# A change to a kernel

A Trainium2 kernel in raw Bass for eight cores. Each change is traced through the code before it is run; then its result is given, and at the end why.

## The inputs

From the reference program:

~~~python
kernel_name = 'mk_seq_preln_d1_jaxref_1024_8257ff'
def setup_inputs(seed: int = 0):
    np.random.seed(seed)
    _w = jnp.asarray
    def _L0_attn_setup():
        import jax, jax.numpy as jnp
        import numpy as np
        HEADS = 16
        DIM_HEAD = 64
        B, T, C = (4, 2048, 1024)
        def apply_rope(x):
            d = x.shape[-1]
            seq_len = x.shape[1]
            inv_freq = 1.0 / 10000.0 ** (jnp.arange(0, d, 2, dtype=jnp.float32) / d)
            pos = jnp.arange(seq_len, dtype=jnp.float32)
            ang = pos[:, None] * inv_freq[None, :]
            sin = jnp.sin(ang)[None]
            cos = jnp.cos(ang)[None]
            x1, x2 = (x[..., 0::2], x[..., 1::2])
            rot = jnp.stack([x1 * cos - x2 * sin, x1 * sin + x2 * cos], axis=-1)
            return rot.reshape(x.shape)
        key = jax.random.key(seed)
        ks = jax.random.split(key, 6)
        inner = HEADS * DIM_HEAD
        w = 0.02
        return {'x': jax.random.normal(ks[0], (B, T, C), dtype=jnp.float32), 'Wq': jax.random.normal(ks[1], (C, inner), dtype=jnp.float32) * w, 'Wk': jax.random.normal(ks[2], (C, inner), dtype=jnp.float32) * w, 'Wv': jax.random.normal(ks[3], (C, inner), dtype=jnp.float32) * w, 'Wo': jax.random.normal(ks[4], (inner, C), dtype=jnp.float32) * w, 'bo': jnp.zeros((C,), dtype=jnp.float32)}
    _L0_attn_in = _L0_attn_setup()
    def _L0_ffn_setup():
        import jax, jax.numpy as jnp
        import numpy as np
        DIM = 1024
        def _reference_tuple_inner(x, W_r, W_k, W_v, mu_r, mu_k):
            B, T, C = x.shape
            x_prev = jnp.concatenate([jnp.zeros((B, 1, C), x.dtype), x[:, :-1, :]], axis=1)
            xr = mu_r * x + (1.0 - mu_r) * x_prev
            xk = mu_k * x + (1.0 - mu_k) * x_prev
            r = jax.nn.sigmoid(jnp.einsum('btc,dc->btd', xr, W_r))
            k = jnp.einsum('btc,dc->btd', xk, W_k)
            k_act = jnp.square(jax.nn.relu(k))
            out = r * jnp.einsum('btc,dc->btd', k_act, W_v)
            new_state = x[:, -1, :]
            return (out, new_state)
        key = jax.random.key(seed)
        ks = jax.random.split(key, 6)
        B, T, C = (8, 2048, DIM)
        x = jax.random.normal(ks[0], (B, T, C), dtype=jnp.float32)
        s = 1.0 / np.sqrt(C)
        W_r = jax.random.uniform(ks[1], (C, C), jnp.float32, -s, s)
        W_k = jax.random.uniform(ks[2], (C, C), jnp.float32, -s, s)
        W_v = jax.random.uniform(ks[3], (C, C), jnp.float32, -s, s)
        mu_r = jax.random.uniform(ks[4], (C,), jnp.float32)
        mu_k = jax.random.uniform(ks[5], (C,), jnp.float32)
        return {'x': x, 'W_r': W_r, 'W_k': W_k, 'W_v': W_v, 'mu_r': mu_r, 'mu_k': mu_k}
    _L0_ffn_in = _L0_ffn_setup()
    _d = {
        "L0_attn_x": _L0_attn_in["x"],
        "L0_attn_Wq": _L0_attn_in["Wq"],
        "L0_attn_Wk": _L0_attn_in["Wk"],
        "L0_attn_Wv": _L0_attn_in["Wv"],
        "L0_attn_Wo": _L0_attn_in["Wo"],
        "L0_attn_bo": _L0_attn_in["bo"],
        "L0_ffn_W_r": _L0_ffn_in["W_r"],
        "L0_ffn_W_k": _L0_ffn_in["W_k"],
        "L0_ffn_W_v": _L0_ffn_in["W_v"],
        "L0_ffn_mu_r": _L0_ffn_in["mu_r"],
        "L0_ffn_mu_k": _L0_ffn_in["mu_k"],
    }
    _x0 = _d["L0_attn_x"]
    _d["L0_attn_x"] = jax.random.normal(jax.random.fold_in(jax.random.key(seed), 1), (8, 2048, 1024), dtype=_x0.dtype)
    del _x0
    return _d
~~~

## The kernel

This version passes the check below.

~~~python
import contextlib
import numpy as np
import ml_dtypes
import concourse.bass as bass
import concourse.mybir as mybir
from concourse.bass_utils import run_bass_kernel_spmd
F32 = mybir.dt.float32
BF16 = mybir.dt.bfloat16
AF = mybir.ActivationFunctionType
ALU = mybir.AluOpType
T, C, H, D = 2048, 1024, 16, 64
NP = H // 2
TT = T // 128
CC = C // 128
TCH = T // 512
BF = ml_dtypes.bfloat16
UNITS = [(p, ic) for p in range(NP) for ic in range(TCH)]
STEPS = [(p, ic, k) for p, ic in UNITS for k in range(4 * ic + 3)]
SP = 36
NS = len(STEPS)
U_FIRST = [SP * p + sum(4 * i + 3 for i in range(ic)) for p, ic in UNITS]
U_LAST = [U_FIRST[u] + 4 * ic + 2 for u, (p, ic) in enumerate(UNITS)]
DIAGONAL = [(0,), (1, 3), (2,)]
MASKED = [1, 3, 4]
def blocks(ic, k):
    if k < 3:
        return [(4 * ic + d, 384 if d == 3 else 0, 128 * d) for d in DIAGONAL[k]]
    return [(k - 3, 0, 0)]
def width(k):
    return 256 if k == 2 else 512
TR_AT = {0: (0,), 1: (1, 2)}
TR_AT.update({tt: (tt + 1,) for tt in range(2, TT - 1)})
GROUPS_AT = {4 * (g // 2) + 3 + g % 2: g for g in range(6)}
FILLERS, MATMULS, AFTER = [], [], []
for _p in range(NP):
    own = [("qk", _p, 6), ("qk", _p, 7)]
    ahead = [("qk", _p + 1, g) for g in range(6)]
    if _p < 4:
        late = [("v", 4 * _p + i, 1) for i in range(4)]
        FILLERS.append(own + late[:1] + ahead[:2] + late[1:2] + ahead[2:4] + late[2:3] + ahead[4:] + late[3:])
        MATMULS.append([4, 2, 2] + [4, 2, 2, 2, 2, 2, 2] + [4, 2, 2, 2, 3, 3, 2, 3, 3, 3, 3]
                       + [4, 2, 2, 2, 2, 3, 3, 2, 3, 3, 3, 3, 3, 3, 4])
        AFTER.append({})
    elif _p < NP - 1:
        FILLERS.append(own + ahead)
        MATMULS.append([4, 2, 2] + [3, 1, 1, 1, 1, 1, 0] + [4, 1, 1, 2, 0, 2, 2, 2, 2, 2, 2]
                       + [4, 1, 1, 2, 2, 2, 0, 2, 2, 2, 2, 2, 2, 2, 2])
        AFTER.append({})
    else:
        FILLERS.append(own + [("wo", i // 2, i % 2) for i in range(24)])
        MATMULS.append([4, 2, 2] + [4, 2, 2, 8, 8, 8, 8] + [8, 8, 8, 8, 7, 7, 6, 6, 6, 7, 6]
                       + [6, 6, 7, 6, 5, 5, 6, 5, 5, 6, 5, 5, 6, 5, 5])
        AFTER.append({15: [("t2", 0, 0)], 17: [("t2", 1, 0)], 19: [("t2", 2, 0)], 20: [("t2", 3, 0)]})
    assert sum(MATMULS[_p]) == 8 * len(FILLERS[_p]) and len(MATMULS[_p]) == SP
def pieces(p, s):
    lo = sum(MATMULS[p][:s])
    hi = lo + MATMULS[p][s]
    return [(i, max(lo, 8 * i) - 8 * i, min(hi, 8 * i + 8) - 8 * i) for i in range(lo // 8, (hi + 7) // 8)]
def finished(p, s):
    done = []
    for i, _, m1 in pieces(p, s):
        if m1 == 8:
            done += [FILLERS[p][i]] + AFTER[p].get(i, [])
    return done
SLOTS = [("qk", 0, g) for g in range(6)]
ROTATE_AT = {}
for _n in range(NS):
    for _user in finished(_n // SP, _n % SP):
        SLOTS.append(_user)
        if _user[0] == "qk":
            ROTATE_AT[_n + (7 if (_n + 7) % SP in (3, 9, 20, 35) else 6)] = _user[1:]
DIVIDE_AT = {U_LAST[u] + (1 if ic == 0 else 0): u for u, (p, ic) in enumerate(UNITS)}
SLOT = {user: i for i, user in enumerate(SLOTS)}
GROUPS = [("wo", i) for i in range(8)]
for _c in range(4):
    GROUPS += [(kind, 8 * _c + i) for kind in ("r", "k", "v") for i in range(8)]
def _rope_tables():
    inv = (1.0 / np.power(np.float32(10000.0),
                          np.arange(0, D, 2, dtype=np.float32) / np.float32(D)))
    pos = np.arange(T, dtype=np.float32)
    ang = pos[None, :] * inv[:, None]
    cos32 = np.cos(ang).astype(np.float32)
    sin32 = np.sin(ang).astype(np.float32)
    cos = np.tile(cos32, (4, 1))
    sgn = np.concatenate([-sin32, sin32], axis=0)
    sinp = np.tile(sgn, (2, 1))
    return cos.astype(BF), sinp.astype(BF)
def _build_nc():
    nc = bass.Bass("TRN2", target_bir_lowering=False)
    x_t = nc.dram_tensor("x", [T, C], F32, kind="ExternalInput")
    wq_t = nc.dram_tensor("wq", [NP, 128, C], F32, kind="ExternalInput")
    wk_t = nc.dram_tensor("wk", [NP, 128, C], F32, kind="ExternalInput")
    wv_t = nc.dram_tensor("wv", [2, C, 512], F32, kind="ExternalInput")
    wo_t = nc.dram_tensor("wo", [C, C], F32, kind="ExternalInput")
    bo_t = nc.dram_tensor("bo", [C], F32, kind="ExternalInput")
    wrt_t = nc.dram_tensor("wrt", [C, C], F32, kind="ExternalInput")
    wkt_t = nc.dram_tensor("wkt", [C, C], F32, kind="ExternalInput")
    wvt_t = nc.dram_tensor("wvt", [C, C], F32, kind="ExternalInput")
    mur_t = nc.dram_tensor("mur", [128, 8], F32, kind="ExternalInput")
    muk_t = nc.dram_tensor("muk", [128, 8], F32, kind="ExternalInput")
    out_t = nc.dram_tensor("out", [T, C], F32, kind="ExternalOutput")
    cos_np, sin_np = _rope_tables()
    cos_t = nc.inline_tensor(np.ascontiguousarray(cos_np), name="cost")
    sin_t = nc.inline_tensor(np.ascontiguousarray(sin_np), name="sint")
    id_t = nc.inline_tensor(np.eye(128, dtype=np.float32).astype(BF), name="idt")
    def sb(name, shape, dt, off):
        return nc.alloc_sbuf_tensor_at(name, shape, dt, offset=off)
    idb = sb("idb", [128, 128], BF16, 20480)
    murb = sb("murb", [128, 8], F32, 20736)
    mukb = sb("mukb", [128, 8], F32, 20768)
    st6 = sb("st6", [128, 48], F32, 20800)
    mv = sb("mv", [128, 32], F32, 20992)
    rstd = sb("rstd", [128, 16], F32, 21120)
    nbias = sb("nbias", [128, 16], F32, 21184)
    rcp = sb("rcp", [128, 16], F32, 21248)
    lnv = sb("lnv", [128, 16], F32, 21312)
    epsb = sb("epsb", [128, 1], F32, 21376)
    H1T, VS, QK, ROPE, EX, AO, WO, BO, AXA, SL = (22528, 55296, 88576, 113152, 129536, 141824, 174592,
                                                  190976, 195072, 219648)
    h1t = sb("h1t", [128, 16384], BF16, H1T)
    vsb = sb("vsb", [128, 16 * 1040], BF16, VS)
    kt = [sb(f"kt{b}", [128, 2048], BF16, QK + 12288 * b) for b in range(2)]
    qt = [sb(f"qt{b}", [128, 2048], BF16, QK + 12288 * b + 4096) for b in range(2)]
    cosb = sb("cosb", [128, 2048], BF16, ROPE)
    sinb = sb("sinb", [128, 2048], BF16, ROPE + 4096)
    qraw = [sb(f"qraw{k}", [128, 512], BF16, ROPE + 8192 + 1024 * k if k < 3 else QK + 2048 * k + 2048) for k in range(5)]
    swp = [sb(f"swp{k}", [128, 512], BF16, ROPE + 11264 + 1024 * k if k < 3 else QK + 2048 * k + 3072) for k in range(5)]
    qcos = sb("qcos", [128, 512], BF16, ROPE + 14336)
    er = [sb(f"er{k}", [128, 1024], BF16, EX + 2048 * k) for k in range(4)]
    em = [sb(f"em{k}", [128, 256], BF16, EX + 8192 + 512 * k) for k in range(4)]
    aoi = [sb(f"aoi{k}", [128, 512], BF16, EX + 10240 + 1024 * k) for k in range(2)]
    ao = sb("ao", [128, 16384], BF16, AO)
    wo = sb("wosb", [128, 8192], BF16, WO)
    bob = sb("bob", [128, 1024], F32, BO)
    wk = [sb(f"wk{b}", [128, 1024], BF16, SL + 4096 * b) for b in range(2)]
    wq = [sb(f"wq{b}", [128, 1024], BF16, SL + 4096 * b + 2048) for b in range(2)]
    ax = ([sb(f"ax{i}", [128, 1024], F32, AXA + 4096 * i) for i in range(6)]
          + [sb("ax6", [128, 1024], F32, QK + 20480)]
          + [sb(f"ax{7 + i}", [128, 1024], F32, H1T + 4096 * i) for i in range(4)]
          + [sb(f"ax{11 + i}", [128, 1024], F32, ROPE + 4096 * i) for i in range(4)]
          + [sb("ax15", [128, 1024], F32, QK + 12288)])
    xring = [sb(f"xri{i}", [128, 1024], F32, AO + 4096 * i) for i in range(4)]
    hscr = [sb(f"hs{k}", [128, 1024], BF16, AO + 16384 + 2048 * k) for k in range(3)]
    wv = sb("wvsb", [128, 8192], BF16, WO)
    wr = sb("wrsb", [128, 8192], BF16, H1T + 16384)
    hT = [sb("hta", [128, 8 * 514], BF16, SL), sb("htb", [128, 8 * 514], BF16, AO)]
    xr = sb("xr", [128, 4096], BF16, QK)
    h2m = [sb(f"h2m{k}", [128, 1024], BF16, QK + 8192 + 2048 * k) for k in range(2)]
    wkt = sb("wktsb", [128, 8192], BF16, VS)
    wvt = sb("wvtsb", [128, 8192], BF16, VS + 16384)
    xk = sb("xk", [128, 4096], BF16, EX)
    vtmp = [sb(f"vtmp{k}", [128, 512], F32, EX + 8192 + 2048 * k) for k in range(2)]
    rsb = sb("rsb", [128, 4096], BF16, AO + 8224)
    ka = sb("ka", [128, 4096], BF16, AO + 16416)
    ktmp = [sb(f"ktmp{k}", [128, 512], BF16, AO + 24608 + 1024 * k) for k in range(4)]
    dmix = sb("dmix", [128, 4096], BF16, WO)
    def x_tile(j):
        return ax[j] if j < 7 else xring[(j - 7) % 4]
    psS = [nc.alloc_psum_tensor(f"psS{k}", [128, 1024], F32) for k in range(2)]
    psO = nc.alloc_psum_tensor("psO", [128, 1024], F32)
    psP = [nc.alloc_psum_tensor(f"psP{k}", [128, 512], F32) for k in range(2)]
    def ring6(m):
        m %= 6
        ps = (psS[0], psS[1], psO)[m // 2]
        return ps[:, 512 * (m % 2):512 * (m % 2) + 512]
    def v_dst(tt, half):
        return bass.AP(vsb, 1040 * tt + 520 * half, [[16640, 128], [130, 4], [65, 2], [1, 64]])
    def ring4(i):
        return psS[i // 2 % 2][:, 512 * (i % 2):512 * (i % 2) + 512]
    def h_now(c, cb):
        return hT[c % 2][:, 514 * cb + 2:514 * cb + 514]
    def h_prev(c, cb):
        return hT[c % 2][:, 514 * cb + 1:514 * cb + 513]
    def h_col(t, col):
        return bass.AP(t, col, [[8 * 514, 128], [514, 8], [1, 1]])
    with contextlib.ExitStack() as stack:
        def sem(name):
            return stack.enter_context(nc.semaphore(name))
        s_id, s_rot, s_mu, s_bo = sem("s_id"), sem("s_rot"), sem("s_mu"), sem("s_bo")
        s_x0 = [sem(f"s_x0{i}") for i in range(7)]
        s_xl = [sem(f"s_xl{i}") for i in range(4)]
        s_wv, s_wqk, s_wo, s_wr, s_wkt, s_wvt = ([sem("s_wv0"), sem("s_wv1")], [sem("s_wqk0"), sem("s_wqk1")], sem("s_wo"), sem("s_wr"),
                                                 sem("s_wkt"), sem("s_wvt"))
        s_ao = [sem("s_ao0"), sem("s_ao1")]
        s_swp = [sem(f"s_swp{k}") for k in range(5)]
        s_ax = [sem(f"s_ax{i}") for i in range(TT)]
        s_out = sem("s_out")
        s_ones, s_msk, s_bias, s_add = sem("s_ones"), sem("s_msk"), sem("s_bias"), sem("s_add")
        s_tr, s_vmm, s_pmm, s_sc, s_pv, s_od = (sem("s_tr"), sem("s_vmm"), sem("s_pmm"), sem("s_sc"),
                                                sem("s_pv"), sem("s_od"))
        s_cmm, s_t2 = sem("s_cmm"), sem("s_t2")
        s_ln, s_rs, s_rs2 = sem("s_ln"), sem("s_rs"), sem("s_rs2")
        s_h1, s_tev, s_vev, s_exp = sem("s_h1"), sem("s_tev"), sem("s_vev"), sem("s_exp")
        s_h2, s_t2ev, s_sg, s_rl, s_kr = sem("s_h2"), sem("s_t2ev"), sem("s_sg"), sem("s_rl"), sem("s_kr")
        s_eps, s_nb, s_nb2 = sem("s_eps"), sem("s_nb"), sem("s_nb2")
        s_self, s_mv, s_pev, s_rope, s_on = sem("s_self"), sem("s_mv"), sem("s_pev"), sem("s_rope"), sem("s_on")
        s_res, s_mv2, s_xr, s_xk, s_v1, s_fin = (sem("s_res"), sem("s_mv2"), sem("s_xr"), sem("s_xk"),
                                                 sem("s_v1"), sem("s_fin"))
        s_hc, s_vd, s_df = sem("s_hc"), sem("s_vd"), sem("s_df")
        blk = stack.enter_context(nc.Block())
        def pe(t):
            def transpose_tile(bank, src):
                for k in range(8):
                    ins = t.matmul(bank[:, 64 * k:64 * k + 64].bitcast(BF16), src[:, 128 * k:128 * (k + 1)],
                                   idb[:, :], start=(k == 0), stop=(k == 7), is_transpose=True)
                return ins
            def first_transpose(j):
                t.wait_ge(s_h1, j + 1)
                if j >= 2:
                    t.wait_ge(s_tev, j - 1)
                transpose_tile(psO[:, 512 * (j % 2):512 * (j % 2) + 512], hscr[j % 3]).then_inc(s_tr, 1)
            def slot_bank(i):
                if i >= 2:
                    t.wait_ge(s_pev, i - 1)
                return psP[i % 2]
            def project(p, g, cb0, cb1):
                i = SLOT[("qk", p, g)]
                bank = slot_bank(i) if cb0 == 0 else psP[i % 2]
                w, tch = (wk, wq)[g % 2][p % 2], g // 2
                if g == 0 and cb0 == 0:
                    t.wait_ge(s_wqk[p % 2], 32 * (p // 2 + 1))
                for cb in range(cb0, cb1):
                    ins = t.matmul(bank[:, :], w[:, 128 * cb:128 * cb + 128],
                                   h1t[:, 2048 * cb + 512 * tch:2048 * cb + 512 * tch + 512],
                                   start=(cb == 0), stop=(cb == CC - 1))
                if cb1 == CC:
                    ins.then_inc(s_pmm, 1)
            def value_project(bank, tt, half, cb0, cb1):
                for cb in range(cb0, cb1):
                    ins = t.matmul(bank, h1t[:, 2048 * cb + 128 * tt:2048 * cb + 128 * tt + 128],
                                   wv[:, 1024 * cb + 512 * half:1024 * cb + 512 * half + 512],
                                   start=(cb == 0), stop=(cb == CC - 1))
                return ins
            def out_project(bank, tt, half, cb0, cb1):
                for cb in range(cb0, cb1):
                    ins = t.matmul(bank, ao[:, 2048 * cb + 128 * tt:2048 * cb + 128 * tt + 128],
                                   wo[:, 1024 * cb + 512 * half:1024 * cb + 512 * half + 512],
                                   start=(cb == 0), stop=(cb == CC - 1))
                return ins
            t.wait_ge(s_id, 16)
            for tt in range(TT):
                for j in TR_AT.get(tt, ()):
                    first_transpose(j)
                t.wait_ge(s_tev, tt + 1)
                if tt == 0:
                    t.wait_ge(s_wv[0], 8 * 16)
                if tt >= 4:
                    t.wait_ge((s_vev, s_vd)[tt % 2], tt // 2 - 1)
                value_project(ring4(tt), tt, 0, 0, CC).then_inc(s_vmm, 1)
                if tt in GROUPS_AT:
                    project(0, GROUPS_AT[tt], 0, CC)
            def scores(n):
                p, ic, k = STEPS[n]
                if k == 0:
                    t.wait_ge(s_rope, 8 * p + 2 * ic + 2)
                if n < 2:
                    t.wait_ge(s_vev, 7 + n)
                    t.wait_ge(s_vd, 7 + n)
                else:
                    t.wait_ge(s_exp, n - 1)
                for J, c0, r0 in blocks(ic, k):
                    for h in range(2):
                        ins = t.matmul(psS[n % 2][:, 512 * h + c0:512 * h + c0 + 512 - r0],
                                       kt[p % 2][64 * h:64 * h + 64, 128 * J:128 * J + 128],
                                       qt[p % 2][64 * h:64 * h + 64, 512 * ic + r0:512 * ic + 512],
                                       start=True, stop=True)
                ins.then_inc(s_sc, 1)
            def values(p, J, h, b, weights, first, final):
                return t.matmul(psO[:, 512 * h + 65 * b:512 * h + 65 * b + 65], weights,
                                vsb[:, 1040 * J + 130 * p + 64 * h:1040 * J + 130 * p + 64 * h + 65],
                                start=first, stop=final, skip_group_check=True)
            def masked_values(n):
                p, ic, k = STEPS[n]
                t.wait_ge(s_msk, 4 * (TCH * p + ic) + MASKED[k])
                for d in DIAGONAL[k]:
                    for h in range(2):
                        ins = values(p, 4 * ic + d, h, d, em[d][:, 128 * h:128 * h + 128], False, ic == 0 and d < 3)
                if k == 2 and ic == 0:
                    ins.then_inc(s_od, 1)
                return ins
            def open_values(n):
                p, ic, k = STEPS[n]
                u = TCH * p + ic
                if k == 0 and u >= 1:
                    t.wait_ge(s_on, u)
                final = n == U_LAST[u]
                for h in range(2):
                    for J, c0, r0 in blocks(ic, k):
                        for b in range(r0 // 128 + (1 if k < 3 else 0), 4):
                            e0 = 512 * h + c0 + 128 * b - r0
                            ins = values(p, J, h, b, er[n % 4][:, e0:e0 + 128], k == 0 and b == 1, final)
                return ins
            def filler(p, s):
                for i, m0, m1 in pieces(p, s):
                    kind, a, half = FILLERS[p][i]
                    slot = SLOT[kind, a, half]
                    if kind == "qk":
                        project(a, half, m0, m1)
                    elif kind == "v":
                        bank = slot_bank(slot) if m0 == 0 else psP[slot % 2]
                        if a == 0 and m0 == 0:
                            t.wait_ge(s_wv[1], 8 * 16)
                        ins = value_project(bank[:, :], a, half, m0, m1)
                        if m1 == CC:
                            ins.then_inc(s_pmm, 1)
                    else:
                        bank = slot_bank(slot) if m0 == 0 else psP[slot % 2]
                        if half == 0 and a % 4 == 0 and m0 == 0:
                            t.wait_ge(s_ao[a // 4 % 2], 16 * (15 + a // 8))
                            t.wait_ge(s_wo, 8 * 16)
                        ins = out_project(bank[:, :], a, half, m0, m1)
                        if m1 == CC:
                            ins.then_inc(s_pmm, 1)
                    for other, u, _ in AFTER[p].get(i, []) if m1 == CC else []:
                        bank = slot_bank(SLOT["t2", u, 0])
                        t.wait_ge(s_h2, u + 1)
                        transpose_tile(bank, h2m[u % 2]).then_inc(s_pmm, 1)
            t.wait_ge(s_ones, 1)
            scores(0)
            scores(1)
            for n in range(NS):
                p, ic, k = STEPS[n]
                if n + 2 < NS:
                    scores(n + 2)
                if n == SP * 4:
                    t.wait_ge(s_pev, SLOT["v", 15, 1] + 1)
                if n >= 1 and STEPS[n - 1][2] < 3:
                    masked_values(n - 1)
                if k == 0:
                    filler(p, n - SP * p)
                t.wait_ge(s_exp, n + 1)
                open_values(n).then_inc(s_pv, 1)
                if k != 0:
                    filler(p, n - SP * p)
            t.wait_ge(s_exp, NS)
            for m in range(4):
                out_project(ring6(m), 12 + m // 2, m % 2, 0, CC - 1)
            t.wait_ge(s_ao[1], 16 * 16)
            for m in range(8):
                if m == 4:
                    t.wait_ge(s_on, 32)
                if m >= 6:
                    t.wait_ge(s_res, m - 5)
                out_project(ring6(m), 12 + m // 2, m % 2, CC - 1 if m < 4 else 0, CC).then_inc(s_cmm, 1)
            def second_transpose(a):
                e = a - 4
                t.wait_ge(s_h2, a + 1)
                if e >= 2:
                    t.wait_ge(s_t2ev, e - 1)
                transpose_tile(psP[e % 2], h2m[a % 2]).then_inc(s_t2, 1)
            t.wait_ge(s_wr, 8 * 16)
            for m in range(8, len(GROUPS)):
                kind, i = GROUPS[m]
                c, g = divmod(i, 8)
                before, j = GROUPS[m - 6]
                t.wait_ge({"wo": s_res, "r": s_sg, "k": s_rl, "v": s_v1}[before], j + 1)
                if kind == "r":
                    if g == 0:
                        t.wait_ge(s_xr, 8 * (c + 1))
                    tt, half = divmod(g, 2)
                    for cb in range(CC):
                        ins = t.matmul(ring6(m), xr[:, 512 * cb + 128 * tt:512 * cb + 128 * tt + 128],
                                       wr[:, 1024 * cb + 512 * half:1024 * cb + 512 * half + 512],
                                       start=(cb == 0), stop=(cb == CC - 1))
                elif kind == "k":
                    if g == 0:
                        t.wait_ge(s_xk, 8 * (c + 1))
                        t.wait_ge(s_wkt, 8 * 16)
                    for cb in range(CC):
                        ins = t.matmul(ring6(m), wkt[:, 1024 * cb + 128 * g:1024 * cb + 128 * g + 128],
                                       xk[:, 512 * cb:512 * cb + 512], start=(cb == 0), stop=(cb == CC - 1))
                else:
                    if g == 0:
                        t.wait_ge(s_kr, 8 * c + CC - 1)
                        t.wait_ge(s_wvt, 8 * 16)
                    tt, half = divmod(g, 2)
                    for dk in range(CC - 1 if g < 2 else CC):
                        ins = t.matmul(ring6(m), ka[:, 512 * dk + 128 * tt:512 * dk + 128 * tt + 128],
                                       wvt[:, 1024 * dk + 512 * half:1024 * dk + 512 * half + 512],
                                       start=(dk == 0), stop=(dk == CC - 1))
                    if g == 0:
                        continue
                    if g == 1:
                        t.wait_ge(s_kr, 8 * c + CC)
                        for half in range(2):
                            ins = t.matmul(ring6(m - 1 + half), ka[:, 512 * (CC - 1):512 * (CC - 1) + 128],
                                           wvt[:, 1024 * (CC - 1) + 512 * half:1024 * (CC - 1) + 512 * half + 512],
                                           start=False, stop=True)
                            if half == 0:
                                ins.then_inc(s_cmm, 1)
                ins.then_inc(s_cmm, 1)
                at = m - 8 - 24 * c
                if c == 0 and at in (2, 4, 6, 8):
                    second_transpose(4 + at // 2 - 1)
                if c < 2 and at in (18, 20, 21, 22):
                    second_transpose(4 * c + 8 + (18, 20, 21, 22).index(at))
        def act(a):
            a.dma_start(idb[:, :], id_t.ap()).then_inc(s_id, 16)
            def first_norm(j):
                a.wait_ge(s_nb, j + 1)
                if j >= 3:
                    a.wait_ge(s_tr, j - 2)
                a.activation(hscr[j % 3][:, :], x_tile(j)[:, :], AF.Identity,
                             scale=rstd[:, j:j + 1], bias=nbias[:, j:j + 1]).then_inc(s_h1, 1)
            def first_evacuate(j):
                a.wait_ge(s_tr, j + 1)
                a.copy(bass.AP(h1t, 128 * j, [[16384, 128], [2048, 8], [1, 128]]),
                       psO[:, 512 * (j % 2):512 * (j % 2) + 512].bitcast(BF16).rearrange("p (a b) -> p a b", a=8)
                       ).then_inc(s_tev, 1)
            def deviation(i, n, s_in, got, s_done):
                a.wait_ge(s_in, got)
                a.activation(lnv[:, i:i + n], mv[:, 2 * i + 1:2 * i + 2 * n:2], AF.Ln,
                             bias=epsb[:, 0:1]).then_inc(s_ln, 1)
                made[0] += 1
                a.wait_ge(s_ln, made[0])
                a.activation(rstd[:, i:i + n], lnv[:, i:i + n], AF.Exp, scale=-0.5).then_inc(s_done, 1)
            made = [0]
            a.preload_act_table_set("natural_log_exp_and_others")
            a.wait_ge(s_eps, 1)
            deviation(0, 1, s_mv, 1, s_rs)
            for j in range(2):
                deviation(j + 1, 1, s_mv, j + 2, s_rs)
                first_norm(j)
            def first_row(j):
                first_evacuate(j)
                if j + 3 < TT:
                    deviation(j + 3, 1, s_mv, j + 4, s_rs)
                if j + 2 < TT:
                    first_norm(j + 2)
            for tt in range(TT):
                for j in TR_AT.get(tt, ()):
                    first_row(j)
                if tt == 3:
                    a.dma_start(cosb[:, :], cos_t.ap()).then_inc(s_rot, 16)
                    a.dma_start(sinb[:, :], sin_t.ap()).then_inc(s_rot, 16)
                if tt % 2 == 0:
                    a.wait_ge(s_vmm, tt + 1)
                    a.copy(v_dst(tt, 0), ring4(tt).rearrange("p (a b c) -> p a b c", a=4, b=2)).then_inc(s_vev, 1)
            NORM_AT = (20, 21, 24, 26, 33, 34)
            def second_norm(i):
                a.wait_ge(s_nb2, i // 4 + 1)
                if i < 2:
                    a.wait_ge(s_sc, SP * (NP - 1))
                elif i < 6:
                    a.wait_ge(s_pmm, SLOT[("t2", i - 2, 0)] + 1)
                else:
                    a.wait_ge(s_t2, i - 5)
                a.activation(h2m[i % 2][:, :], ax[i][:, :], AF.Identity,
                             scale=rstd[:, i:i + 1], bias=nbias[:, i:i + 1]).then_inc(s_h2, 1)
            for n, (p, ic, k) in enumerate(STEPS):
                w = width(k)
                a.wait_ge(s_sc, n + 1)
                if n >= 4:
                    a.wait_ge(s_pv, n - 3)
                    pp, pic, pk = STEPS[n - 4]
                    if pk < 3:
                        a.wait_ge(s_msk, 4 * (TCH * pp + pic) + MASKED[pk])
                a.activation(er[n % 4][:, :].rearrange("p (a b) -> p a b", a=2)[:, :, 0:w],
                             psS[n % 2][:, :].rearrange("p (a b) -> p a b", a=2)[:, :, 0:w],
                             AF.Exp, scale=0.125).then_inc(s_exp, 1)
                last = n - SP * (NP - 1)
                if last == 17:
                    deviation(0, 4, s_mv2, 4, s_rs2)
                if last == 28:
                    deviation(4, 4, s_mv2, 8, s_rs2)
                if last in NORM_AT:
                    second_norm(NORM_AT.index(last))
            def second_evacuate(i):
                c, e = i // 4, i - 4
                a.wait_ge(s_t2, e + 1)
                if c >= 2 and i % 4 == 0:
                    a.wait_ge(s_xk, 8 * (c - 1))
                    a.wait_ge(s_hc, c)
                a.copy(bass.AP(hT[c % 2], 2 + 128 * (i % 4), [[8 * 514, 128], [514, 8], [1, 128]]),
                       psP[e % 2][:, :].bitcast(BF16).rearrange("p (a b) -> p a b", a=8)).then_inc(s_t2ev, 1)
            for c in range(4):
                base = 8 + 24 * c
                if c < 3:
                    a.preload_act_table_set("sigmoid_and_others")
                for i in range(8):
                    m = base + i
                    a.wait_ge(s_cmm, m + 1)
                    if c >= 1:
                        a.wait_ge(s_v1, 8 * (c - 1) + i + 1)
                    a.activation(rsb[:, 512 * i:512 * i + 512], ring6(m), AF.Sigmoid).then_inc(s_sg, 1)
                    if c == 0 and i in (2, 4, 6):
                        second_evacuate(4 + i // 2 - 1)
                        if i < 6:
                            second_norm(6 + i // 2 - 1)
                for i in range(8):
                    m = base + 8 + i
                    e = 8 * c + i
                    a.wait_ge(s_cmm, m + 1)
                    if c >= 1 and i == 0:
                        a.wait_ge(s_cmm, base)
                    if e >= 4:
                        a.wait_ge(s_kr, e - 3)
                    a.activation(ktmp[i % 4][:, :], ring6(m), AF.Relu).then_inc(s_rl, 1)
                    a.wait_ge(s_rl, e + 1)
                    a.activation(ka[:, 512 * i:512 * i + 512], ktmp[i % 4][:, :], AF.Square).then_inc(s_kr, 1)
                    if c == 0 and i == 0:
                        second_evacuate(7)
                if c < 2:
                    i = 4 * c + 8
                    a.preload_act_table_set("natural_log_exp_and_others")
                    deviation(i, 4, s_mv2, i + 4, s_rs2)
                    second_norm(i)
                    second_norm(i + 1)
                    second_evacuate(i)
                    second_norm(i + 2)
                    second_evacuate(i + 1)
                    second_norm(i + 3)
                    second_evacuate(i + 2)
                    second_evacuate(i + 3)
        def dve(v):
            count = [0]
            def chain(ins):
                ins.then_inc(s_self, 1)
                count[0] += 1
                v.wait_ge(s_self, count[0])
            def norm_stats(i, src, s_done):
                k = i % 4
                v.bn_stats(st6[:, 12 * k:12 * k + 6], src[:, 0:512]).then_inc(s_self, 1)
                count[0] += 1
                chain(v.bn_stats(st6[:, 12 * k + 6:12 * k + 12], src[:, 512:1024]))
                v.bn_aggr(mv[:, 2 * i:2 * i + 2], st6[:, 12 * k:12 * k + 12]).then_inc(s_done, 1)
            def row_shift(i, n, s_in, got, s_done):
                v.wait_ge(s_in, got)
                v.scalar_tensor_tensor(nbias[:, i:i + n], mv[:, 2 * i:2 * i + 2 * n:2], -1.0, rstd[:, i:i + n],
                                       ALU.mult, ALU.mult).then_inc(s_done, 1)
            def project_evacuate(p, g):
                i = SLOT["qk", p, g]
                v.wait_ge(s_pmm, i + 1)
                v.tensor_copy(qraw[(8 * p + g) % 5][:, :], psP[i % 2][:, :]).then_inc(s_pev, 1)
            def rotate(p, g):
                e = 8 * p + g
                tch = g // 2
                cols = slice(512 * tch, 512 * tch + 512)
                qr, sw = qraw[e % 5], swp[e % 5]
                v.wait_ge(s_pev, SLOT["qk", p, g] + 1)
                if e >= 1:
                    v.wait_ge(s_rope, e)
                v.tensor_mul(qcos[:, :], qr[:, :], cosb[:, cols]).then_inc(s_self, 1)
                count[0] += 1
                v.wait_ge(s_swp[e % 5], 64 * (e // 5 + 1))
                chain(v.tensor_mul(sw[:, :], sw[:, :], sinb[:, cols]))
                v.tensor_add((kt, qt)[g % 2][p % 2][:, cols], qcos[:, :], sw[:, :]).then_inc(s_rope, 1)
            def value_evacuate(tt):
                v.wait_ge(s_vmm, tt + 1)
                v.tensor_copy(v_dst(tt, 0), ring4(tt).rearrange("p (a b c) -> p a b c", a=4, b=2)).then_inc(s_vd, 1)
            v.memset(epsb[:, :], 1e-5).then_inc(s_eps, 1)
            for j in range(TT):
                if j < 7:
                    v.wait_ge(s_x0[j], 16)
                else:
                    v.wait_ge(s_xl[(j - 7) % 4], 16 * ((j - 7) // 4 + 1))
                norm_stats(j, x_tile(j), s_mv)
                if j >= 1:
                    row_shift(j - 1, 1, s_rs, j, s_nb)
                if j >= 5 and j % 2 == 1:
                    value_evacuate(j - 4)
                if j - 4 in GROUPS_AT:
                    project_evacuate(0, GROUPS_AT[j - 4])
                if j == 12:
                    v.wait_ge(s_rot, 2 * 16)
                if j in (12, 13):
                    rotate(0, j - 12)
            row_shift(TT - 1, 1, s_rs, TT, s_nb)
            value_evacuate(13)
            project_evacuate(0, 5)
            rotate(0, 2)
            value_evacuate(15)
            for g in range(3, 6):
                rotate(0, g)
            def normalise(u):
                p, ic = UNITS[u]
                if ic == 0:
                    v.wait_ge(s_od, p + 1)
                else:
                    v.wait_ge(s_pv, U_LAST[u] + 1)
                rc = rcp[:, 8 * (u % 2):8 * (u % 2) + 8]
                chain(v.reciprocal(rc.rearrange("p (a b) -> p a b", a=2),
                                   bass.AP(psO, 64, [[1024, 128], [448, 2], [65, 4]])))
                if u >= 2:
                    v.wait_ge(s_ao[u % 2], 16 * (u // 2))
                v.tensor_mul(bass.AP(aoi[u % 2], 0, [[512, 128], [64, 2], [128, 4], [1, 64]]),
                             bass.AP(psO, 0, [[1024, 128], [513, 2], [65, 4], [1, 64]]),
                             bass.AP(rcp, 8 * (u % 2), [[16, 128], [4, 2], [1, 4], [0, 64]])).then_inc(s_on, 1)
            def evacuate(kind, a, half):
                i = SLOT[kind, a, half]
                if kind == "qk":
                    project_evacuate(a, half)
                elif kind == "v":
                    v.wait_ge(s_pmm, i + 1)
                    v.tensor_copy(v_dst(a, half), psP[i % 2][:, :].rearrange("p (a b c) -> p a b c", a=4, b=2)
                                  ).then_inc(s_pev, 1)
                elif kind == "wo":
                    v.wait_ge(s_pmm, i + 1)
                    if a >= 10:
                        v.wait_ge(s_bias, a - 9)
                    xs = ax[a][:, 512 * half:512 * half + 512]
                    v.tensor_add(xs, xs, psP[i % 2][:, :]).then_inc(s_pev, 1)
                else:
                    v.wait_ge(s_pmm, i + 1)
                    v.tensor_copy(bass.AP(hT[0], 2 + 128 * a, [[8 * 514, 128], [514, 8], [1, 128]]),
                                  psP[i % 2][:, :].bitcast(BF16).rearrange("p (a b) -> p a b", a=8)
                                  ).then_inc(s_pev, 1)
            def tile_stats(a):
                if a < 12:
                    v.wait_ge(s_pev, SLOT["wo", a, 1] + 1)
                else:
                    v.wait_ge(s_res, 2 * (a - 12) + 2)
                norm_stats(a, ax[a], s_mv2)
            def difference(c, cb):
                dst = vsb[:, 1040 * (8 + cb):1040 * (8 + cb) + 512] if c == 0 else dmix[:, 512 * cb:512 * cb + 512]
                v.tensor_sub(dst, h_now(c, cb), h_prev(c, cb)).then_inc(s_df, 1)
            def mix(c, cb, mu, dst, s_done):
                src = vsb[:, 1040 * (8 + cb):1040 * (8 + cb) + 512] if c == 0 else dmix[:, 512 * cb:512 * cb + 512]
                v.wait_ge(s_df, CC * c + cb + 1)
                v.scalar_tensor_tensor(dst[:, 512 * cb:512 * cb + 512], src,
                                       mu[:, cb:cb + 1], h_prev(c, cb), ALU.mult, ALU.add).then_inc(s_done, 1)
            def receptance_mix(c, cbs):
                for cb in cbs:
                    if cb == 0:
                        difference(c, 0)
                    if cb + 1 < CC:
                        difference(c, cb + 1)
                    mix(c, cb, murb, xr, s_xr)
            BIAS_AT = {19: 7, 23: 8, 26: 9}
            STATS_AT = {8: 0, 10: 1, 12: 2, 14: 3, 18: 4, 20: 5, 24: 6, 25: 7}
            MIX_AT = {30: (0, 1), 31: (2,), 32: (3, 4), 33: (5,), 34: (6,), 35: (7,)}
            def last_pair(s):
                if s == 5:
                    v.memset(h_col(hT[0], 1), 0.0).then_inc(s_hc, 1)
                if s in STATS_AT:
                    tile_stats(STATS_AT[s])
                if s == 17:
                    row_shift(0, 4, s_rs2, 1, s_nb2)
                if s == 27:
                    row_shift(4, 4, s_rs2, 2, s_nb2)
                if s in MIX_AT:
                    if s == 30:
                        v.wait_ge(s_mu, 2 * 16)
                        v.wait_ge(s_hc, 1)
                        v.wait_ge(s_pev, SLOT["t2", 3, 0] + 1)
                    receptance_mix(0, MIX_AT[s])
            def bias(a):
                if a >= 7:
                    v.wait_ge(s_ax[a], 16)
                v.wait_ge(s_bo, 16)
                chain(v.tensor_add(ax[a][:, :], ax[a][:, :], bob[:, :]))
            for n, (p, ic, k) in enumerate(STEPS):
                s = n - SP * p
                if s == 3:
                    normalise(TCH * p)
                elif n in U_LAST and ic > 0:
                    normalise(TCH * p + ic)
                for kind, a, half in finished(p, s):
                    evacuate(kind, a, half)
                if n in ROTATE_AT:
                    rotate(*ROTATE_AT[n])
                if p == NP - 1 and s in BIAS_AT:
                    bias(BIAS_AT[s])
                if p < NP - 1 and s == 28:
                    bias(p)
                if p == NP - 1:
                    last_pair(s)
            def residual(m):
                a, half = 12 + m // 2, m % 2
                v.wait_ge(s_cmm, m + 1)
                v.wait_ge(s_bias, a - 9)
                xs = ax[a][:, 512 * half:512 * half + 512]
                v.tensor_add(xs, xs, ring6(m)).then_inc(s_res, 1)
            v.wait_ge(s_pv, NS)
            for i in range(CC):
                mix(0, i, mukb, xk, s_xk)
                residual(i)
            for a in range(8, 16):
                tile_stats(a)
            for c in range(4):
                base = 8 + 24 * c
                if c < 3:
                    v.wait_ge(s_t2ev, 4 * (c + 1))
                    v.tensor_copy(h_col(hT[(c + 1) % 2], 1), h_col(hT[c % 2], 513)).then_inc(s_hc, 1)
                    v.wait_ge(s_hc, c + 2)
                    v.wait_ge(s_cmm, base + 8)
                    receptance_mix(c + 1, range(CC))
                if c < 2:
                    row_shift(4 * c + 8, 4, s_rs2, c + 3, s_nb2)
                for i in range(8):
                    m, e = base + 16 + i, 8 * c + i
                    v.wait_ge(s_cmm, m + 1)
                    v.wait_ge(s_sg, e + 1)
                    if e >= 26:
                        v.wait_ge(s_fin, e - 25)
                    elif e >= 2:
                        v.wait_ge(s_add, e - 1)
                    v.tensor_mul(vtmp[i % 2][:, :], ring6(m), rsb[:, 512 * i:512 * i + 512]).then_inc(s_v1, 1)
                    if c < 3:
                        mix(c + 1, i, mukb, xk, s_xk)
                    else:
                        a, half = 12 + i // 2, i % 2
                        xs = ax[a][:, 512 * half:512 * half + 512]
                        v.wait_ge(s_v1, e + 1)
                        v.tensor_add(xs, xs, vtmp[i % 2][:, :]).then_inc(s_fin, 1)
        def pool(g):
            def load(dst, src, cb, s_w):
                g.dma_start(dst[:, 1024 * cb:1024 * (cb + 1)], src[128 * cb:128 * (cb + 1), :]).then_inc(s_w, 16)
            def load_slice(p, dst, src):
                g.dma_start(dst[p % 2][:, :], src[p, :, :]).then_inc(s_wqk[p % 2], 16)
            def load_values(half):
                for cb in range(CC):
                    g.dma_start(wv[:, 1024 * cb + 512 * half:1024 * cb + 512 * half + 512],
                                wv_t[half, 128 * cb:128 * (cb + 1), :]).then_inc(s_wv[half], 16)
            load_values(0)
            load_slice(0, wk, wk_t)
            load_slice(0, wq, wq_t)
            g.memset(bass.AP(vsb, 64, [[16640, 128], [130, 128], [1, 1]]), 1.0).then_inc(s_ones, 1)
            g.wait_ge(s_h1, TT - 1)
            load_values(1)
            load_slice(1, wk, wk_t)
            load_slice(1, wq, wq_t)
            def bias(a):
                g.wait_ge(s_ax[a], 16)
                g.tensor_add(ax[a][:, :], ax[a][:, :], bob[:, :]).then_inc(s_bias, 1)
            WO_AT = (16, 19, 20, 23, 24, 25, 26, 27)
            for u, (p, ic) in enumerate(UNITS):
                for k in range(3):
                    n = U_FIRST[u] + k
                    g.wait_ge(s_exp, n + 1)
                    if u >= 1:
                        g.wait_ge(s_pv, U_FIRST[u - 1] + k + 2)
                    for d in DIAGONAL[k]:
                        c0 = 384 if d == 3 else 0
                        g.affine_select(em[d][:, :].rearrange("p (a b) -> p a b", a=2),
                                        er[n % 4][:, :].rearrange("p (a b) -> p a b", a=2)[:, :, c0:c0 + 128],
                                        [[0, 2], [1, 128]], ALU.is_ge, 0.0, base=0, channel_multiplier=-1
                                        ).then_inc(s_msk, 1)
                if ic in (1, 2) and p < NP - 2:
                    g.wait_ge(s_pmm, SLOT["qk", p, 7] + 1)
                    load_slice(p + 2, (wk, wq)[ic - 1], (wk_t, wq_t)[ic - 1])
                if u in WO_AT:
                    g.wait_ge(s_pmm, SLOT["v", 15, 1] + 1)
                    load(wo, wo_t, WO_AT.index(u), s_wo)
                if ic == 2 and p == NP - 1:
                    g.wait_ge(s_pmm, SLOT["qk", p, 7] + 1)
                    for cb in range(CC):
                        load(wr, wrt_t, cb, s_wr)
            for a in range(10, 15):
                bias(a)
            g.wait_ge(s_pv, NS)
            for cb in range(CC):
                load(wkt, wkt_t, cb, s_wkt)
            bias(15)
            g.wait_ge(s_xk, CC)
            for cb in range(CC):
                load(wvt, wvt_t, cb, s_wvt)
            for e in range(24):
                a, half = e // 2, e % 2
                xs = ax[a][:, 512 * half:512 * half + 512]
                g.wait_ge(s_v1, e + 1)
                g.tensor_add(xs, xs, vtmp[e % 2][:, :]).then_inc(s_add, 1)
        def sync(sy):
            def swap(e):
                p, g = divmod(e, 8)
                sy.wait_ge(s_pev, SLOT["qk", p, g] + 1)
                if e >= 5:
                    sy.wait_ge(s_rope, e - 4)
                for d0, s0 in ((0, 32), (32, 0), (64, 96), (96, 64)):
                    sy.dma_start(swp[e % 5][d0:d0 + 32, :], qraw[e % 5][s0:s0 + 32, :]).then_inc(s_swp[e % 5], 16)
            for j in range(TT):
                if j < 7:
                    if j >= 2:
                        sy.wait_ge(s_x0[j - 2], 16)
                    sy.dma_start(ax[j][:, :], x_t[128 * j:128 * (j + 1), :]).then_inc(s_x0[j], 16)
                    continue
                if j >= 11:
                    sy.wait_ge(s_h1, j - 3)
                sy.dma_start(xring[(j - 7) % 4][:, :], x_t[128 * j:128 * (j + 1), :]).then_inc(s_xl[(j - 7) % 4], 16)
                if j in (11, 15):
                    swap((j - 11) // 2)
                    swap((j - 11) // 2 + 1)
            def reload(a):
                sy.dma_start(ax[a][:, :], x_t[128 * a:128 * (a + 1), :]).then_inc(s_ax[a], 16)
            def unit_move(u):
                p, ic = UNITS[u]
                sy.wait_ge(s_on, u + 1)
                sy.dma_start_transpose(
                    ao[:, 2048 * p + 512 * ic:2048 * p + 512 * ic + 512].rearrange("p (a b) -> p a b", a=4),
                    aoi[u % 2][:, :]).then_inc(s_ao[u % 2], 16)
            swap(4)
            swap(5)
            for n, (p, ic, k) in enumerate(STEPS):
                for kind, a, g in finished(p, n - SP * p):
                    if kind == "qk":
                        swap(8 * a + g)
                if n in DIVIDE_AT:
                    unit_move(DIVIDE_AT[n])
                if n == 15:
                    sy.dma_start(bob[:, :], bass.AP(bo_t, 0, [[0, 128], [1, 1024]])).then_inc(s_bo, 16)
                if n == SP:
                    sy.dma_start(murb[:, :], mur_t[:, :]).then_inc(s_mu, 16)
                    sy.dma_start(mukb[:, :], muk_t[:, :]).then_inc(s_mu, 16)
                if n == SP * (NP - 1) + 5:
                    sy.wait_ge(s_pmm, SLOT["qk", 7, 7] + 1)
                    for a in range(7, 11):
                        reload(a)
                if n == SP * (NP - 1) + 13:
                    sy.wait_ge(s_rope, 64)
                    for a in range(11, 15):
                        reload(a)
            sy.wait_ge(s_sc, NS)
            reload(15)
            for a in range(TT):
                if a < 12:
                    sy.wait_ge(s_add, 2 * a + 2)
                else:
                    sy.wait_ge(s_fin, 2 * (a - 12) + 2)
                sy.dma_start(out_t[128 * a:128 * (a + 1), :], ax[a][:, :]).then_inc(s_out, 16)
            sy.wait_ge(s_out, 16 * TT)
        blk.tensor(pe)
        blk.scalar(act)
        blk.vector(dve)
        blk.gpsimd(pool)
        blk.sync(sync)
    return nc
_PERM = np.concatenate(
    [64 * h + np.concatenate([np.arange(0, 64, 2), np.arange(1, 64, 2)])
     for h in range(H)])
def _by_pair(w):
    return np.ascontiguousarray(w.reshape(CC, 128, NP, 128).transpose(2, 1, 0, 3).reshape(NP, 128, C))
def kernel(L0_attn_x, L0_attn_Wq, L0_attn_Wk, L0_attn_Wv, L0_attn_Wo, L0_attn_bo,
           L0_ffn_W_r, L0_ffn_W_k, L0_ffn_W_v, L0_ffn_mu_r, L0_ffn_mu_k):
    x = np.ascontiguousarray(np.asarray(L0_attn_x, dtype=np.float32))
    wq = _by_pair(np.asarray(L0_attn_Wq, dtype=np.float32)[:, _PERM])
    wk = _by_pair(np.asarray(L0_attn_Wk, dtype=np.float32)[:, _PERM])
    wv = np.ascontiguousarray(np.asarray(L0_attn_Wv, dtype=np.float32).reshape(C, 2, 512).transpose(1, 0, 2))
    wo = np.ascontiguousarray(np.asarray(L0_attn_Wo, dtype=np.float32))
    bo = np.ascontiguousarray(np.asarray(L0_attn_bo, dtype=np.float32))
    wrt = np.ascontiguousarray(np.asarray(L0_ffn_W_r, dtype=np.float32).T)
    wkt = np.ascontiguousarray(np.asarray(L0_ffn_W_k, dtype=np.float32).T)
    wvt = np.ascontiguousarray(np.asarray(L0_ffn_W_v, dtype=np.float32).T)
    mur = np.ascontiguousarray(np.asarray(L0_ffn_mu_r, dtype=np.float32).reshape(8, 128).T)
    muk = np.ascontiguousarray(np.asarray(L0_ffn_mu_k, dtype=np.float32).reshape(8, 128).T)
    nc = _build_nc()
    in_maps = []
    for b in range(8):
        in_maps.append({"x": np.ascontiguousarray(x[b]), "wq": wq, "wk": wk,
                        "wv": wv, "wo": wo, "bo": bo, "wrt": wrt, "wkt": wkt,
                        "wvt": wvt, "mur": mur, "muk": muk})
    res = run_bass_kernel_spmd(nc, in_maps, core_ids=list(range(8)))
    return np.stack([r["out"] for r in res.results], axis=0)
~~~

## The check

Each version is built for the chip and then run in the instruction-level simulator with its race detector on. The run must end, and the outputs must be finite and agree with the reference within bounds. A version can fail by a data race, a semaphore race, a deadlock, NaN or inf, wrong values, a read of memory that it has not written, or a refusal by the build. The simulator fills memory that was never written with NaN and refuses most reads of bytes that still belong to an earlier tile.

## Change 1, to the kernel above

~~~diff
--- before.py
+++ after.py
@@ -48,8 +48,8 @@
         AFTER.append({})
     else:
         FILLERS.append(own + [("wo", i // 2, i % 2) for i in range(24)])
-        MATMULS.append([4, 2, 2] + [4, 2, 2, 8, 8, 8, 8] + [8, 8, 8, 8, 7, 7, 6, 6, 6, 7, 6]
-                       + [6, 6, 7, 6, 5, 5, 6, 5, 5, 6, 5, 5, 6, 5, 5])
+        MATMULS.append([4, 1, 1] + [4, 2, 2, 2, 8, 8, 8] + [8, 8, 8, 8, 8, 8, 7, 7, 7, 7, 7]
+                       + [7, 7, 7, 6, 5, 5, 6, 5, 5, 6, 5, 5, 6, 5, 5])
         AFTER.append({15: [("t2", 0, 0)], 17: [("t2", 1, 0)], 19: [("t2", 2, 0)], 20: [("t2", 3, 0)]})
     assert sum(MATMULS[_p]) == 8 * len(FILLERS[_p]) and len(MATMULS[_p]) == SP
 def pieces(p, s):
@@ -630,7 +630,7 @@
             STATS_AT = {8: 0, 10: 1, 12: 2, 14: 3, 18: 4, 20: 5, 24: 6, 25: 7}
             MIX_AT = {30: (0, 1), 31: (2,), 32: (3, 4), 33: (5,), 34: (6,), 35: (7,)}
             def last_pair(s):
-                if s == 5:
+                if s == 7:
                     v.memset(h_col(hT[0], 1), 0.0).then_inc(s_hc, 1)
                 if s in STATS_AT:
                     tile_stats(STATS_AT[s])
@@ -801,7 +801,7 @@
                 if n == SP:
                     sy.dma_start(murb[:, :], mur_t[:, :]).then_inc(s_mu, 16)
                     sy.dma_start(mukb[:, :], muk_t[:, :]).then_inc(s_mu, 16)
-                if n == SP * (NP - 1) + 5:
+                if n == SP * (NP - 1) + 6:
                     sy.wait_ge(s_pmm, SLOT["qk", 7, 7] + 1)
                     for a in range(7, 11):
                         reload(a)
~~~

### Trace

1. The hunks, in order.
 - Hunk 1: the last pair's `MATMULS` row. It shifts when fillers finish, so `SLOTS`, `ROTATE_AT`, PSUM banks psP0/psP1, `s_pmm`, `s_pev` and `swap` timing.
 - Hunk 2: the DVE memset of column 1 of `hT[0]` moves from s 5 to 7 (region SL, `s_hc`).
 - Hunk 3: the sync reload of ax[7..10] moves from step 5 to 6 (region H1T, `s_ax`).

2. Sums. The new running totals are s0 4, s1 5, s2 6, s3 10, s4 12, s5 14, s6 16, s7 24, s8 32, then +8 a step to s15 88, then 95, 102, 109, 116, 123, s21 130, 137, s23 144, 150, 155, 160, 166, 171, 176, 182, 187, 192, 198, 203, s35 208. The fillers are 2+24=26, so 8*26=208, and the entries number 3+7+11+15=36. The assert holds. From s22 on the totals equal the old ones (137, 144).

3. Slot numbering. `SLOTS` appends in filler order with each `AFTER` behind its item, so a user's bank parity is unchanged. Completion: qk(7,6) s3, qk(7,7) s6, wo(0,·) s7/s8, wo(1,·) s9/s10, wo(2,·) s11/s12, wo(3,·) s13/s14, wo(4,·) s15/s17, wo(5,·) s18/s19, wo(6,·) s20/s21, wo(7,·) s22/s23.

4. Does a statistic run before its row? `STATS_AT` has 8:0, 10:1, 12:2, 14:3, 18:4, 20:5, 24:6, 25:7. Second halves are done at s8, 10, 12, 14, 17, 19, 21, 23. Where equal, `evacuate` precedes `last_pair` in the same trip, so `v.wait_ge(s_pev, SLOT["wo", a, 1] + 1)` is met by DVE's own earlier increment. There is no self-deadlock.

5. Rotations. qk(7,6) at s3: (3+7)=10 is not in the list, so s9. qk(7,7) at s6: 13 is not in the list, so s12. qk(7,5) finished at s35 of pair 6, giving s5. Order 61, 62, 63 is kept, as `v.wait_ge(s_rope, e)` needs. No two share a step. Scores of unit ic=3 start at s21 and are issued at PE trip 19 with `s_rope` >= 64; DVE supplies that at s12. For ic=2, issued at trip 8, the need is 62, supplied at s5.

6. Can `swap` stall sync into a cycle? At sync s3, swap(62) now comes before `unit_move(28)` (DIVIDE_AT 2+1). It waits for the evacuation of (7,6). DVE s3 first runs `normalise(28)` on `s_od`, raised by `masked_values` before PE's s3 filler, then evacuates. PE's filler at s3 opens item 1, needing slot (7,5) evacuated in pair 6. `s_rope` >= 58 is long met. No cycle. swap(63) at s6 needs `s_rope` >= 59, met in pair 6. qraw[2] and qraw[3] were last used by 57 and 58, already rotated; each rotate waited on its swap DMA.

7. Out-projection gates. wo(0,0) opens at s7 and waits `s_ao[0]` >= 240, the fifteenth even unit, u=28, moved at sync s3. wo(4,0) opens at s15 on u=29, moved s9. wo(8,0) opens at s24 on u=30, moved s20. None is later than its consumer.

8. Does the memset overwrite live weights? hT[0] starts at SL with block pitch 1028 bytes, so column 1 hits wk/wq slots, up to byte 7198 in wq[1]. The last reader is qk(7,7), finishing at PE s6. DVE s6 runs `project_evacuate`, which waits `s_pmm`; the memset at s7 follows it. At s 5 it would have been early; the move closes this. `s_hc` is first waited at s30.

9. Reload. ax[7..10] overlay the first 16 KiB of h1t. The line `sy.wait_ge(s_pmm, SLOT["qk", 7, 7] + 1)` still guards it, and sync at s6 does swap(63) first, which needs the same projection. The later reload waits `s_rope` 64, given at DVE s12, before DMA over ROPE. `bias(7)` at s19 waits `s_ax[7]`; wo(7,0) is evacuated at s22.

10. Transposes. t2 0 follows item 15 at PE s21 and waits `s_h2` 1 from ACT trip 20, whose `s_nb2` comes from DVE s17 and `s_rs2` from ACT 17 with four stats done at s14. ACT 24 then waits t2 0, PE s21. t2 1 at s23 needs ACT trip 21. h2m[0] overlays qraw[3]/swp[3], used by rotation 63 at DVE s12; the row_shift behind `s_nb2` comes at s17, after chained instructions at s12. That closes the overlay.

11. Bank waits at k=0 steps, where filler precedes `open_values`. s10 opens item 5, needing item 3 evacuated at DVE s8. At s21, t2 0 needs item 14, evacuated at DVE s20 after `normalise(30)`, which needs `open_values(20)`; that precedes filler 20. Item 16 needs item 15, evacuated at DVE s21. All advance. The Trainium skill's PSUM page asks for same-bank accesses of two engines to be guarded; `slot_bank` and `s_pmm` do so.

12. Weighing. No fault was found. The riskiest access is the `hT[0]` memset over live wq[1]; the `s_pmm` wait in `project_evacuate` at s6 closes it. The forecast is a pass.

Verdict before the run: it passes the check (chance of passing: 94 in 100).

### Result

The version passed the check. It also gave the right result on a Trainium2 chip.

## Why change 1 passed

A near version failed with a data race:

~~~text
RaceCondition: Single-core race (core 0)
WRITE(hta_114) without proper synchronization with prior op READ(wq1_88) which is PE instruction #3389, but this WRITE is only synchronized with PE instructions through #3388.
Prior Instruction I-4331 :  PE Matmult out=[dt.float32@psP1_set:[[512, 128], [1, 512]]] in=[dt.bfloat16@h1t_53_set+1536:[[16384, 128], [1, 512]], dt.bfloat16@wq1_88_set:[[1024, 128], [1, 128]]] start_tensor_calc=True stop_tensor_calc=False tile_size=(128, 128) tile_position=(0, 0) 
Current Instruction I-8421 : DVE Memset out=[dt.bfloat16@hta_114_set+1:[[4112, 128], [514, 8]]] mode=Const constant=0  update:S[s_hc]++1
~~~

From that version to this one:

~~~diff
--- before.py
+++ after.py
@@ -631,5 +631,5 @@
             MIX_AT = {30: (0, 1), 31: (2,), 32: (3, 4), 33: (5,), 34: (6,), 35: (7,)}
             def last_pair(s):
-                if s == 5:
+                if s == 7:
                     v.memset(h_col(hT[0], 1), 0.0).then_inc(s_hc, 1)
                 if s in STATS_AT:
~~~

The place that could most easily break is the memset of column 1 of `hT[0]`. Its eight elements lie at SL + 2 + 1028·cb, bytes 2 to 7199. The last two, at 6170 and 7198, fall in `wq[1]` (6144 to 8191), which qk(7,7) reads; its cb = 0 matmul reads 6144 to 6399, so it is the one at 6170 that this matmul meets.

With the new `MATMULS` row the totals run 4, 5, 6, 10, 12, 14, 16, so qk(7,7) ends at s 6. There DVE runs `project_evacuate`, whose `v.wait_ge(s_pmm, i + 1)` covers the whole projection. `if s == 7:` puts the memset behind that wait.

The near version kept `s == 5`. By then DVE's newest wait on a projection was the one for qk(7,6), at s 3. The message fits: the write is synchronized through PE #3388, and #3389 reads `wq1_88` with `h1t` at +1536 and start set. That is the cb = 0 matmul of qk(7,7), right after qk(7,6).

In the kernel before the change the totals were 4, 6, 8, 12, 14, 16, so qk(7,7) ended at s 5 and was evacuated ahead of the memset in the same trip. The rule, from code and message: where one engine overwrites what another engine reads, the overwrite must follow a wait that covers the last reader. On the chip the near version is not run.

The trace in hindsight. Step 8 decided it: it placed column 1 in `wq[1]`, found qk(7,7) ending at PE s6, named the `s_pmm` wait, and said that s 5 "would have been early", which the near version's message bears out.



The totals of step 2, the finish steps of step 3 and the bank waits of step 11 recount as written. Step 10 closes thinly: the last reader of `swp[3]` in rotation 63 is the unchained `tensor_add`, so its order before `h2m[0]` rests on DVE finishing in order up to the `row_shift` at s 17. The pass leaves no cycle in steps 6 and 11 in the run made. No step rested on left-out lines.

To carry over. When a schedule table moves the last read of a buffer to a later step, recompute that step from the running totals, and check that each overwrite of the overlaid bytes still comes after a wait on that read's completion.
